# Two-layer adaptive-layernorm transformer, causal attention and feed-forward, over eight sequences

A Trainium2 kernel in raw Bass, and a series of changes to it. Each change is traced through the code, then its result is given.

A Python planner with a rough time model merges fixed item sequences for the 16 units (8 batches by 2 layers) into one list, `ITEMS`. Each engine then walks the whole list and emits only its own share of each item. The object `Place` counts the items already walked, and most wait thresholds are formed from those counts, so semaphores and not the model order the engines. Most matmul results pass through `RING` = 4 PSUM banks guarded by `filled` and `freed`, the score maxima pass through `SMALL` = 3 banks, and the masked exponentials pass through `HELD` = 4 slots of `probs`. Weights, gates and biases are reloaded for every unit by `pre_loads` and `post_loads`, and the residual stream lives in three slots of `x_res`.

## The inputs

The reference program's inputs, by name, type and shape:

~~~text
L0_attn_x: float32 [8, 1024, 256]
L0_attn_W_query: float32 [256, 256]
L0_attn_W_key: float32 [256, 256]
L0_attn_W_value: float32 [256, 256]
L0_attn_W_proj: float32 [256, 256]
L0_attn_b_proj: float32 [256]
L0_ffn_W_r: float32 [256, 256]
L0_ffn_W_k: float32 [256, 256]
L0_ffn_W_v: float32 [256, 256]
L0_ffn_mu_r: float32 [256]
L0_ffn_mu_k: float32 [256]
L0_c: float32 [8, 256]
L0_wmod: float32 [256, 1536]
L1_attn_Wq: float32 [256, 256]
L1_attn_Wk: float32 [256, 256]
L1_attn_Wv: float32 [256, 256]
L1_attn_Wo: float32 [256, 256]
L1_ffn_W: float32 [256, 256]
L1_ffn_b: float32 [256]
L1_ffn_lora_down: float32 [4, 100]
L1_ffn_lora_up: float32 [50, 4]
L1_ffn_down_aux: float32 [100, 256]
L1_ffn_up_aux: float32 [256, 50]
L1_c: float32 [8, 256]
L1_wmod: float32 [256, 1536]
~~~

## The kernel

This version passes the check below. Parts that the changes do not touch are left out, as marked.

~~~python
import numpy as np
import concourse.bass as bass
from concourse import mybir
from contextlib import ExitStack
B, T, D = 8, 1024, 256
H, DH = 16, 16
P = 128
NT = T // P
FC = D // P
GH = 4
NG = H // GH
HPT = P // DH
BANK = 512
RING = 4
SMALL = 3
HELD = 4
BLOCKS = T // BANK
HH = H // 2
LAYERS = 2
EPS = 1e-5
SCALE = 0.25
NEG = -1e30
HALF = P // 2
PAIR_N = GH // 2
CHUNKS = 2
ROW_ALIBI = 3 * DH
N_ALIBI = 3
ROW_MAX = DH
N_MAX = 2
MAX_UNIT = 64.0
BLOCK_OF = ((0, 1, 0), (0, 0, 1))
SAVE_DMAS = 2 * 4
STACK_DMAS = 2 * 3
UNITS = [(0, 0)] + [u for b in range(1, B) for u in ((b, 0), (b - 1, 1))] + [(B - 1, 1)]
N_UNITS = len(UNITS)
STREAMS = 3
V_HALVES = 4
def chained(unit):
    return unit < N_UNITS and UNITS[unit][1] == 1 and UNITS[unit - 2] == (UNITS[unit][0], 0)
def block_tiles(blk):
    return [(kt, max(0, kt * P - blk * BANK)) for kt in range((blk + 1) * BANK // P)]
def is_diagonal(blk, kt):
    return kt >= blk * (BANK // P)
def score_turns(blk):
    out = []
    for kt, q0 in block_tiles(blk):
        n = 1 if BANK - q0 > BANK // 2 else PAIR_N
        out += [(kt, q0, tuple(range(h, h + n))) for h in range(0, PAIR_N, n)]
    return out
MAX_BANKS = (((0, 0, 0), (2, 0, P)), ((1, 0, 0), (5, 1, 2 * P)), ((3, 0, 0),), ((4, 0, 0),), ((4, 1, 0), (6, 1, P)),
             ((5, 0, 0),), ((6, 0, 0),), ((7, 0, 0),), ((7, 1, 0),))
def piece_width(qt, blk):
    return BANK if qt // 4 > blk else (qt % 4 + 1) * P
LN_STEPS = 33
def all_of(kind, unit, *more):
    return [(kind, unit, *more, n) for n in range(4)]
def turned(unit, which):
    return [("turned", unit, which, fc, tb) for fc in range(FC) for tb in range(2)]
def layernorm_items(unit, which):
    return [("ln", unit, which, n) for n in range(LN_STEPS)]
def post_sequence(unit):
    batch, layer = UNITS[unit]
    y, add = all_of("y", unit), all_of("y_add", unit)
    out = [("scale", unit, 0), ("scale", unit, 1)]
    if layer == 0:
        out += all_of("bias", unit) + all_of("proj", unit) + layernorm_items(unit, 1) + turned(unit, 1)
        out += [("mix", unit, fc, tb, part) for tb in range(2) for part in range(3) for fc in range(FC)]
        k, s = ([(kind, unit, ft, tb) for ft in range(FC) for tb in range(2)] for kind in ("key", "square"))
        out += all_of("gate", unit) + [*k[:3], s[0], k[3], *s[1:]]
        out += [y[0], y[1], add[0], y[2], add[1], y[3], add[2], add[3]]
    else:
        out += all_of("proj", unit) + layernorm_items(unit, 1) + all_of("bias", unit) + turned(unit, 1)
        st = all_of("store", unit)
        ld = all_of("x_load", batch + STREAMS) if batch + STREAMS < B else []
        out += [y[0], y[1], add[0], st[0], y[2], add[1], st[1], y[3], *ld[:1], add[2], st[2], *ld[1:2], add[3], st[3],
                *ld[2:]]
    return out + ([("post_loads", unit + 1)] if unit + 1 < N_UNITS else [])
QK_LAGS = (0.0, 0.9107, 2.6000, 2.8000, 7.4551)
def pre_sequence(unit):
    layer = UNITS[unit][1]
    out = layernorm_items(unit, 0) + turned(unit, 0)
    kinds, lags = (("qk", "rope", "sum", "hi", "split"), QK_LAGS) if layer else (("qk", "hi", "split"), QK_LAGS[:3])
    for ft in range(FC):
        steps = sorted(((n + lag, kind, n) for kind, lag in zip(kinds, lags) for n in range(4)), key=lambda x: x[0])
        out += [(kind, unit, ft, n // 2, n % 2) for _, kind, n in steps] + [("parts_save", unit, ft)]
    out += [("value", unit, half, n) for half in range(2) for n in range(2)]
    return out + ([("pre_loads", unit + 1)] if unit + 1 < N_UNITS else [])
HALVED = ("proj", "gate", "y", "key", "qk", "value")
def pe_cost(item):
    return {"proj": 1720, "gate": 1720, "y": 1720, "key": 1720, "qk": 1720, "value": 1740, "rope": 860,
            "turned": 440}.get(item[0], 0)
def step_columns(step):
    return sum(piece_width(qt, blk) for qt, blk, _ in step[4])
def pe_time(item):
    kind = item[0]
    if kind == "score":
        return CHUNKS * len(item[6]) * (BANK - item[5]) * 0.42
    if kind == "context":
        return (BANK - item[5]) * 1.667
    if kind == "max":
        return step_columns(item) * 0.42
    if kind == "half":
        return pe_cost(item[2]) / 2
    return pe_cost(item) / (2 if kind in HALVED else 1)
BURST = 2
PULL = {"score": 0.0400, "context": 0.0246, "max": 0.0400, "pre": 0.0400, "post": 0.0561}
AHEAD = {"score": 0.0100, "context": 0.0100, "max": 0.8411, "pre": 1.1458, "post": 0.0100}
EASE, TURN_COST = 300.0000, 71.8639
SEEN, DMA_NS = 105.4835, 500.0000
ROWS_FIRST = 395.9642
class Model:
    def __init__(self):
        self.free = {"PE": 0.0, "ACT": 0.0, "DVE": 0.0, "POOL": 0.0, "SP": 0.0}
        self.ring, self.small, self.shape = [0.0] * RING, [0.0] * SMALL, None
        self.turn = self.step = 0
        self.ready, self.pipe = {}, 0.0
    def at(self, *keys):
        return max([self.ready.get(k, 0.0) for k in keys], default=0.0)
    def run(self, engine, ready, cost, seen=SEEN):
        begin = max(self.free[engine], ready)
        self.free[engine] = begin + cost
        return begin + cost + seen
    def moved(self, begin, kb, rate=0.130):
        self.pipe = max(self.pipe, begin + 900) + kb / rate
        return self.pipe + 700
    def shape_of(self, item):
        return {"score": 64, "max": 64, "context": 32}.get(item[0], 128)
    def needs(self, item):
        kind, unit = item[0], item[1]
        if kind == "half":
            return max(self.needs(item[2]), self.ring[self.turn % RING])
        if kind == "score":
            g, blk, kt = item[2:5]
            own = self.at(("rows", unit, g)) if (blk, kt) == (0, 0) else 0.0
            return max(own, self.ring[self.turn % RING], self.ring[(self.turn + 1) % RING])
        if kind == "context":
            return max(self.at(("probs", *item[1:5])), self.at("saved") if item[4] == 0 else 0.0)
        if kind == "max":
            return max(self.at(("stack", unit, item[2])), self.small[self.step % SMALL], self.small[(self.step + 1) % SMALL])
        if kind == "rows":
            return max(self.at(("join", unit, item[2])), self.ring[self.turn % RING])
        own = {"proj": [("ctx", unit), ("scale", unit)], "turned": [("xn", unit)], "qk": [("h", unit), ("pre_loads", unit)], "value": [("h", unit)],
               "gate": [("mix", unit)], "key": [("mix", unit)], "y": [("h", unit), ("square", unit), ("scale", unit), ("bias", unit, 3)],
               "rope": [("qk", *item[1:])]}[kind]
        bank = 0.0 if item in self.ready else self.ring[self.turn % RING]
        return max(self.at(*own), bank)
    def other_needs(self, item):
        kind, unit = item[0], item[1]
        if kind == "parts_save":
            return max(self.at(("split", *item[1:], w, tb)) for w in range(2) for tb in range(2)), "SP"
        if kind == "ln":
            if item[3] >= LN_STEPS - NT:
                return self.at("factors"), "ACT"
            return (self.at(("x", UNITS[unit][0])) if item[3] == 0 else self.at("ln") if item[3] >= NT else 0.0), "DVE"
        if kind == "mix":
            return (self.at(("h", unit)), "POOL") if item[4] == 0 else (self.at("diff"), "DVE")
        return {"bias": (self.at(("xn", unit)) if UNITS[unit % N_UNITS][1] else 0.0, "POOL"),
                "square": (self.at(("key", *item[1:])), "POOL"),
                "y_add": (self.at(("y", *item[1:])), "DVE"), "sum": (self.at(("rope", *item[1:])), "POOL"),
                "hi": (self.at(("sum" if UNITS[unit][1] else "qk", *item[1:])), "ACT"),
                "scale": (self.at(("post_loads", unit)), "POOL"), "post_loads": (self.at(("x", UNITS[unit - 1][0])), "SP"),
                "pre_loads": (self.at("v"), "SP"),
                "store": (self.at(("x", UNITS[unit][0])), "SP"), "x_load": (self.at("stored"), "SP"),
                "split": (self.at(("hi", *item[1:])), "POOL")}.get(kind, (0.0, "SP"))
    def other(self, item):
        kind = item[0]
        begin, engine = self.other_needs(item)
        if kind == "ln":
            n = item[3]
            if engine == "ACT":
                self.ready["xn", item[1]] = self.run("ACT", begin, 490)
            elif n < NT:
                self.ready["ln"] = self.run("DVE", begin, 330)
                if n == 0 and item[2] == 0 and UNITS[item[1]][1]:
                    self.moved(self.run("SP", begin, 900), 1024, 0.180)
            else:
                end = self.run("DVE", begin, 600 if n == NT else 77 if n < LN_STEPS - NT else 0, 110)
                self.ready["ln"] = self.ready["factors"] = end
        elif kind == "mix":
            end = self.run(engine, begin, 1220 if engine == "POOL" else 660)
            if engine == "POOL":
                self.ready["diff"] = end
            else:
                self.ready["mix", item[1]] = end
        elif kind in ("bias", "square", "sum", "split"):
            self.ready[("square", item[1]) if kind == "square" else (kind, *item[1:])] = self.run("POOL", begin, 1220)
        elif kind == "y_add":
            batch, layer = UNITS[item[1]]
            self.ready["x", batch] = self.run("DVE", begin, 20 if layer else 600)
        elif kind == "store":
            self.ready["stored"] = self.moved(self.run("SP", begin, 450), 256, 0.180)
        elif kind == "x_load":
            self.ready["x", item[1]] = self.moved(self.run("SP", begin, 450), 256, 0.180)
        elif kind == "hi":
            self.ready[kind, *item[1:]] = self.run("ACT", begin, 490)
        elif kind == "scale":
            self.ready[kind, item[1]] = self.run("POOL", begin, 1220 if item[2] else 2110)
        elif kind == "post_loads":
            self.ready[kind, item[1]] = self.moved(self.run("SP", begin, 2200), 1900, 0.180)
        elif kind == "pre_loads":
            self.ready[kind, item[1]] = self.moved(self.run("SP", begin, 450), 768, 0.180)
        elif kind == "parts_save":
            self.ready[kind, item[1], item[2]] = self.moved(self.run("SP", begin, 3600), 2048, 0.180)
    def bank(self, end):
        self.ring[self.turn % RING] = end
        self.turn += 1
    def play(self, item):
        kind, unit = item[0], item[1]
        begin = max(self.free["PE"], self.needs(item))
        shape = self.shape_of(item)
        if shape != self.shape:
            begin, self.shape = begin + TURN_COST, shape
        if kind == "half":
            self.ready[item[2]] = 0.0
            self.free["PE"] = begin + pe_cost(item[2]) / 2
            return
        if kind == "score":
            g, blk, kt, q0, pairs = item[2:]
            width = (BANK - q0) * len(pairs)
            end = self.free["PE"] = begin + CHUNKS * width * 0.42 + 20
            for _ in range(2):
                done = self.run("ACT", end + SEEN, width * 0.833 + 55)
                self.bank(done)
            if pairs[-1] == PAIR_N - 1:
                self.ready["exp" if is_diagonal(blk, kt) else "probs", *item[1:5]] = done
        elif kind == "context":
            self.free["PE"] = begin + (BANK - item[5]) * 1.667 + 10
            self.ready["context"] = self.free["PE"] + SEEN
        elif kind == "max":
            end = self.free["PE"] = begin + step_columns(item) * 0.42 + 10
            for _ in range(2):
                cost = sum(piece_width(qt, blk) * 1.04 + 75 for qt, blk, _ in item[4])
# ... lines 233 to 251 left out
def max_stream(unit):
    return [("max", unit, g, pair, pieces) for g in range(NG) for pair in range(PAIR_N) for pieces in MAX_BANKS]
def on_pe(item):
    return item[0] in HALVED or item[0] in ("half", "turned", "rope")
# ... lines 256 to 275 left out
    def emit(item, name=None):
        out.append(item)
        seen.add(item)
        if name and item[0] != "x_load":
            kind = item[0]
            own = kind if kind in ("proj", "turned", "ln") else "save" if kind == "parts_save" else None
            for k in {(item[1], own), (item[1], None), *([(item[1], "pe")] if on_pe(item) else [])}:
                pending[name][k] -= 1
    def open_(name, unit, what=None):
        return pending[name].get((unit, what), 0) > 0
# ... lines 286 to 357 left out
    def after(item):
        if item[0] == "save":
            model.ready["saved"] = model.ready["copied", *item[1:4]] = model.run("ACT", model.at("context"), 490)
        elif item[0] == "norm":
            ready = model.at(("copied", *item[1:4])) if item[4] == 0 else model.at("norm")
            model.ready["norm"] = model.run("DVE", ready, (640, 200, 330, 640)[item[4]], 110)
            model.ready["ctx", item[1]] = model.ready["norm"] + 100
        elif item[0] == "mask":
            model.ready["probs", *item[1:5]] = model.run("POOL", model.at(("exp", *item[1:5])), 590)
# ... lines 367 to 403 left out
        def price(option):
            name, item = option
            cost = max(0.0, model.needs(item) - model.free["PE"])
            if model.shape_of(item) != model.shape:
                cost += TURN_COST
            if name == "rows":
                return cost - ROWS_FIRST
            return cost - PULL[name] * (done * all_[name] - taken[name] + AHEAD[name] * all_[name] / N_UNITS)
# ... lines 412 to 442 left out
MODEL = Model()
ITEMS = [("x_load", 0, n) for n in range(4)] + [("pre_loads", 0), ("spill", 0), ("post_loads", 0)]
ITEMS += [("x_load", b, n) for b in range(1, STREAMS) for n in range(4)]
ITEMS += plan(MODEL)
TURN_KINDS = ("score", "rows", "proj", "turned", "gate", "key", "y", "qk", "rope", "value")
# ... lines 448 to 469 left out
CONTEXTS = NG * sum(len(block_tiles(blk)) for blk in range(BLOCKS))
def context_number(unit, g, blk, kt):
    return unit * CONTEXTS + g * (CONTEXTS // NG) + (len(block_tiles(0)) if blk else 0) + kt
class Place:
    def __init__(self):
        self.counts, self.turns, self.normed, self.rows = {}, {}, {}, {}
    def own(self, kind):
        return self.counts.get(kind, 0)
    def now(self, kind, more=0, unit=1):
        return (self.own(kind) + more) * unit
    def turn(self):
        return self.own("turn")
    def slot(self, turn=None):
        return (self.turn() if turn is None else turn) % RING
    def uses(self, turn):
        return turn // RING
    def small(self, parity):
        return (self.own("max") + parity) % SMALL
    def done(self, item):
        if item[0] in TURN_KINDS:
            self.turns[item] = self.turn()
            if item[0] == "score":
                self.turns[item[:5]] = self.turn() + 1
        for k, n in events(item).items():
            self.counts[k] = self.counts.get(k, 0) + n
        if item[0] == "ln" and item[3] == LN_STEPS - 1:
            self.normed[item[1], item[2]] = self.own("normed")
        if item[0] == "rows":
            self.rows[item[1], item[2]] = self.own(f"rows_{item[2] % 2}")
def adaln_program(nc, x, c0, c1, wmod0, wmod1, wqkv, wout, bias, wffn, mu, lora, wbase, rope, rows_c, out):
    f32, f16, bf16, i32 = mybir.dt.float32, mybir.dt.float16, mybir.dt.bfloat16, mybir.dt.int32
    ALU = mybir.AluOpType
    ACT = mybir.ActivationFunctionType
    AX = mybir.AxisListType.X
# ... lines 504 to 506 left out
    image = nc.dram_tensor("image", (2, LAYERS, H, HALF, T), f16, kind="Internal").ap()
    lo_dram = nc.dram_tensor("lo_dram", (2, LAYERS, H, DH, T), f16, kind="Internal").ap()
    gate_dram = nc.dram_tensor("gate_dram", (B, LAYERS, 2 * D), f32, kind="Internal").ap()
    weff_dram = nc.dram_tensor("weff_dram", (P, FC * D), f32, kind="Internal").ap()
    ctx = ExitStack()
    with ctx:
        def sb(name, shape, dt=f32):
            return ctx.enter_context(nc.sbuf_tensor(name, shape, dt))
        def sem(name):
            return ctx.enter_context(nc.semaphore(name))
# ... lines 517 to 576 left out
        big = ctx.enter_context(nc.psum_tensor("big", [P, RING, BANK], f32))
        ctx_ps = ctx.enter_context(nc.psum_tensor("ctx_ps", [P, BANK], f32))
        small = ctx.enter_context(nc.psum_tensor("small", [P, SMALL, BANK], f32))
# ... lines 580 to 621 left out
        def wait_filled(eng, at, more=0):
            eng.wait_ge(filled, at.now("turn", 1 + more))
        def rows_of(parity):
            return slice(parity * HALF, (parity + 1) * HALF)
        def wait_bank(eng, at, more=0):
            turn = at.turn() + more
            eng.wait_ge(freed[at.slot(turn)], at.uses(turn) + 1)
        def wait_emptied(eng, at, turn):
            eng.wait_ge(freed[at.slot(turn)], at.uses(turn) + 2)
        def wait_all_emptied(eng, at, turns):
            for turn in {at.slot(t): t for t in sorted(turns)}.values():
                wait_emptied(eng, at, turn)
        def walk(step):
            at = Place()
            for item in ITEMS:
                step(at, item)
                at.done(item)
# ... lines 639 to 641 left out
        def _(sp):
            def load(dst, src):
                sp.dma_start(dst, src).then_inc(consts_in, 16)
# ... lines 645 to 654 left out
            def step(at, item):
                kind, unit = item[0], item[1]
                batch, layer = UNITS[unit]
                stream = batch % STREAMS
                if kind == "spill":
                    sp.wait_ge(pro_v, 7)
                    sp.dma_start(gate_dram.rearrange("b l n -> b (l n)"), gate_raw).then_inc(gates_out, 16)
                    sp.dma_start(weff_dram, w_lin.rearrange("p c n -> p (c n)")).then_inc(gates_out, 16)
                    sp.wait_ge(gates_out, 32)
                    sp.wait_ge(pro_v, 8)
                    sp.wait_ge(stacks_clear, 2)
                    for w in range(2):
                        for l in range(LAYERS):
                            sp.dma_start(image[w, l, :, ROW_ALIBI:], tail_rows[w * (1 + l)])\
                                .then_inc(rows_in, 16)
                    for parity in range(2):
                        m = parity * HALF + ROW_MAX
                        sp.dma_start(stack_k[m:m + N_MAX, 1], unit_rows[:, 0:HH]).then_inc(rows_in, 16)
                    sp.wait_ge(rows_in, 16 * 6)
                elif kind == "post_loads":
                    if unit:
                        sp.wait_ge(y_added, at.now("y_add"))
                    src = wout[layer].rearrange("(g p) n -> p g n", p=P)
                    sp.dma_start(w_out[:], src).then_inc(post_loaded, 16)
                    if layer == 0:
                        sp.dma_start(w_ffn[:], wffn.rearrange("w (c p) n -> p w c n", p=P)).then_inc(post_loaded, 16)
# ... lines 681 to 683 left out
                    sp.dma_start(gates[:].rearrange("p g n -> p (g n)"), gsrc.broadcast_to([P, 2 * D]))\
                        .then_inc(post_loaded, 16)
                    sp.dma_start(bias_bc[:], bias[layer:layer + 1, :].broadcast_to([P, D])).then_inc(post_loaded, 16)
                elif kind == "pre_loads":
                    if unit:
# ... lines 689 to 694 left out
                elif kind == "parts_save":
# ... lines 696 to 702 left out
                    for w in range(2):
                        for n, s in enumerate(BLOCK_OF[w]):
                            sp.dma_start(image[w, layer, heads, n * DH:(n + 1) * DH], parts[:, w, s])\
                                .then_inc(parts_saved, 16)
                        sp.dma_start(lo_dram[w, layer, heads], parts[:, w, 1]).then_inc(parts_saved, 16)
# ... lines 708 to 731 left out
                elif kind == "store":
                    sp.wait_ge(y_added, at.now("y_add"))
                    n = item[2]
                    sp.dma_start(out[batch].rearrange("(t p) n -> p t n", p=P)[:, 2 * n:2 * n + 2],
                                 x_res[:, stream, 2 * n:2 * n + 2]).then_inc(stored, 16)
                elif kind == "x_load":
                    b, n = item[1], item[2]
                    if b >= STREAMS:
                        sp.wait_ge(stored, at.now("store", 0, 16))
                    sp.dma_start(x_res[:, b % STREAMS, 2 * n:2 * n + 2],
                                 x[b].rearrange("(t p) n -> p t n", p=P)[:, 2 * n:2 * n + 2])\
                        .then_inc(x_loaded[b % STREAMS], 16)
            walk(step)
            sp.wait_ge(stored, 16 * 4 * B)
        @block.gpsimd
        def _(pool):
# ... lines 748 to 760 left out
            def step(at, item):
# ... lines 762 to 764 left out
                if kind == "mask":
                    _, _, g_, blk, kt, q0 = item
                    wait_emptied(pool, at, at.turns["score", unit, g_, blk, kt] - 1)
                    wait_emptied(pool, at, at.turns["score", unit, g_, blk, kt])
                    diag = probs[:, context_number(unit, g_, blk, kt) % HELD, :, q0:q0 + P]
                    g.affine_select(out=diag, in_=diag, compare_op=ALU.is_ge, fill=0.0, base=0,
# ... lines 771 to 787 left out
                elif kind == "mix" and item[4] == 0:
                    _, _, fc, tb, _ = item
                    if (fc, tb) == (0, 0):
                        wait_all_emptied(pool, at, [at.turns["turned", unit, 1, c, k] for c in range(FC) for k in range(2)])
                    to = slice(tb * BANK, (tb + 1) * BANK)
                    g.tensor_tensor(k_act[:, fc, to], hT[:, fc, 1 + tb * BANK:1 + (tb + 1) * BANK], hT[:, fc, to],
                                    ALU.subtract).then_inc(diff_ready, 1)
                elif kind == "square":
                    _, _, ft, tb = item
                    wait_emptied(pool, at, at.turns["key", unit, ft, tb])
                    own = k_act[:, ft, tb * BANK:(tb + 1) * BANK]
                    g.tensor_tensor(own, own, own, ALU.mult).then_inc(squared, 1)
                elif kind == "sum":
                    _, _, ft, w, tb = item
                    own, n = qk32[:, w, tb * BANK:(tb + 1) * BANK], at.own("sum")
                    wait_emptied(pool, at, at.turns["rope", unit, ft, w, tb])
                    pool.wait_ge(rope_cos_ready, at.now("sum", 1))
                    g.tensor_tensor(own, rope_cos[:, n % 2], rope_sin[:, n % 2], ALU.add).then_inc(sum_done, 1)
# ... lines 806 to 811 left out
                elif kind == "rope":
# ... lines 813 to 815 left out
                    n = at.own("rope")
                    wait_emptied(pool, at, at.turns["qk", unit, ft, w, tb])
                    if at.own("sum"):
                        pool.wait_ge(sum_done, at.now("sum"))
# ... lines 820 to 825 left out
        def _(act):
            s = nc.scalar
            act.wait_ge(consts_in, 16 * n_consts)
            s.activation(silu_e, silu_in, ACT.Exp, scale=-1.0).then_inc(silu_exp, 1)
            def step(at, item):
                kind, unit = item[0], item[1]
# ... lines 832 to 854 left out
                elif kind == "turned":
                    _, _, which, fc, tb = item
                    act.wait_ge(modc_ready, at.normed[unit, which])
                    wait_filled(act, at)
                    col = which * 2 + fc
# ... lines 860 to 869 left out
                elif kind == "hi":
# ... lines 871 to 873 left out
                    else:
                        wait_emptied(act, at, at.turns["qk", unit, ft, w, tb])
                    if at.own("parts_save"):
                        act.wait_ge(parts_saved, at.now("parts_save", 0, 16 * SAVE_DMAS))
# ... lines 878 to 892 left out
                elif kind == "gate":
                    n = item[2]
                    wait_filled(act, at)
                    s.activation(r_gate[:, 2 * n:2 * n + 2, :], bank.rearrange("p (t n) -> p t n", t=2), ACT.Tanh,
                                 scale=0.5).then_inc(emptied, 1)
                elif kind == "key":
                    _, _, ft, tb = item
# ... lines 900 to 903 left out
        def _(dve):
# ... lines 905 to 926 left out
            dve.wait_ge(pro_mm, 4)
            v.tensor_copy(gate_raw[:, 0:2 * D], ctx_ps[0:B]).then_inc(v_chain, 1)
            v.tensor_copy(gate_raw[:, 2 * D:], big[0:B, 0, :]).then_inc(v_chain, 1)
            dve.wait_ge(v_chain, 2)
            v.tensor_scalar(gate_neg, gate_raw, -1.0, None, ALU.mult).then_inc(v_chain, 1)
            v.tensor_scalar(gate_sgn, gate_raw, 0.0, 2.0, ALU.is_ge, ALU.mult).then_inc(v_chain, 1)
            dve.wait_ge(v_chain, 4)
            v.tensor_tensor(gate_abs, gate_raw, gate_neg, ALU.max).then_inc(v_chain, 1)
            dve.wait_ge(v_chain, 5)
            v.tensor_scalar(gate_sgn, gate_sgn, -1.0, None, ALU.add).then_inc(v_chain, 1)
            v.tensor_scalar(gate_abs, gate_abs, 0.25, None, ALU.max).then_inc(v_chain, 1)
            dve.wait_ge(v_chain, 7)
            v.tensor_tensor(gate_raw, gate_sgn, gate_abs, ALU.mult).then_inc(pro_v, 1)
            dve.wait_ge(pro_mm, 5)
            ps_mod = small[:, 0, 0:16 * B].rearrange("p (k b) -> p k b", b=B)
            for l in range(LAYERS):
                v.tensor_copy(modT[:, 8 * l:8 * l + 4, :], ps_mod[:, 8 * l:8 * l + 4, :]).then_inc(v_chain, 1)
                v.tensor_scalar_add(modT[:, 8 * l + 4:8 * l + 8, :], ps_mod[:, 8 * l + 4:8 * l + 8, :], 1.0)\
                    .then_inc(v_chain, 1)
            dve.wait_ge(pro_v, 7)
            dve.wait_ge(consts_set, 3)
            v.memset(ctx_ps[:], 0.0).then_inc(v_chain, 1)
            v.memset(mx[:], 3.0 * NEG).then_inc(v_chain, 1)
            dve.wait_ge(v_chain, 13)
            v.memset(hT[:, :, 0:1], 0.0).then_inc(pro_v, 1)
            CHAIN0 = 13
            chain, scaled_at = [0], [CHAIN0]
            def link(at, ins):
                mark(ins)
                linked(at)
            def mark(ins):
                chain[0] += 1
                ins.then_inc(v_chain, 1)
            def linked(at):
                dve.wait_ge(v_chain, CHAIN0 + chain[0])
            def layernorm(at, unit, which, n):
                batch, layer = UNITS[unit]
                own = x_res[:, batch % STREAMS]
                if n == 0:
                    if which:
                        wait_all_emptied(dve, at, [at.turns["proj", unit, k] for k in range(4)])
                    elif layer:
                        dve.wait_ge(y_added, at.now("y_add"))
                    else:
                        dve.wait_ge(x_loaded[batch % STREAMS], at.now(f"x_{batch % STREAMS}", 0, 16))
                    if at.own("normed"):
                        dve.wait_ge(xn_ready, at.now("normed"))
                    if unit:
                        wait_all_emptied(dve, at, [at.turns[i] for i in turned(unit - 1, which)])
                    cols = modT[:, 8 * layer:8 * layer + 8, batch:batch + 1]
                    v.tensor_copy(modc[:, which], cols.rearrange("p k o -> p (k o)")).then_inc(modc_ready, 1)
                if n < NT:
                    ins = v.bn_stats(stats[:, n, :], own[:, n, :])
                    if n == NT - 1:
                        mark(ins)
                    return
                if n >= LN_STEPS - NT:
                    return
                linked(at)
                n -= NT
                if n == 0:
# ... lines 988 to 1008 left out
            def step(at, item):
# ... lines 1010 to 1014 left out
                if kind == "max":
                    _, _, g, pair, pieces = item
                    dve.wait_ge(s_filled, at.now("max", 2))
                    for parity in range(2):
                        for qt, blk, col in pieces:
# ... lines 1020 to 1024 left out
                            else:
                                last = v.tensor_tensor_reduce(
                                    out=held, in0=held, in1=mask[:, BANK - width:],
                                    scale=1.0, scalar=3.0 * NEG, op0=ALU.add, op1=ALU.max, accum_out=to)
                        last.then_inc(s_freed, 1)
                elif kind == "join":
# ... lines 1031 to 1034 left out
                elif kind == "rows":
# ... lines 1036 to 1038 left out
                    wait_filled(dve, at)
                    turned = bank[0:GH * NT, 0:P]
                    link(at, v.tensor_scalar(m_hi[:, g % 2, :], turned, -1.0 / MAX_UNIT, None, ALU.mult))
                    v.scalar_tensor_tensor(out=m_lo[:, g % 2, :], in0=turned, scalar=-1.0 / MAX_UNIT,
                                           in1=m_hi[:, g % 2, :], op0=ALU.mult, op1=ALU.subtract).then_inc(emptied, 1)
                elif kind == "norm":
                    _, _, g, blk, part = item
                    n = unit * NG * BLOCKS + g * BLOCKS + blk + 2
                    own = ctx_b[:].rearrange("p (c r) -> p c r", r=32)
                    pair = ctx_n[:, blk].rearrange("p (c r) -> p c r", r=32)
                    if part == 0:
                        dve.wait_ge(ctx_saved, n)
                        dve.wait_ge(v_chain, scaled_at[0])
                        v.transpose(ctx_b[:], ctx_u[:]).then_inc(u_read, 1)
                    elif part == 1:
                        dve.wait_ge(u_read, n)
                        mark(v.reciprocal(own[:, :, DH:DH + 1], own[:, :, DH:DH + 1]))
                    elif part == 2:
                        linked(at)
                        mark(v.tensor_tensor(pair[:, :, DH * (g % 2):DH * (g % 2 + 1)], own[:, :, 0:DH],
                                             own[:, :, DH:DH + 1].broadcast_to([P, BANK // 32, DH]), ALU.mult))
                        scaled_at[0] = CHAIN0 + chain[0]
                    else:
                        linked(at)
                        v.transpose(ctxT[:, g // 2, blk * BANK:(blk + 1) * BANK], ctx_n[:, blk]).then_inc(ctx_ready, 1)
                elif kind == "proj":
                    n = item[2]
                    if layer == 0 and n == 0:
                        dve.wait_ge(biased, at.now("bias"))
                    wait_filled(dve, at)
                    own = x_res[:, stream, 2 * n:2 * n + 2, :]
                    v.tensor_tensor(own, own, bank.rearrange("p (t n) -> p t n", t=2), ALU.add).then_inc(emptied, 1)
                elif kind == "ln":
                    layernorm(at, unit, item[2], item[3])
                elif kind == "mix":
                    _, _, fc, tb, part = item
                    to = slice(tb * BANK, (tb + 1) * BANK)
# ... lines 1076 to 1084 left out
                elif kind == "y":
# ... lines 1086 to 1088 left out
                    if layer and n == 0:
                        dve.wait_ge(biased, at.now("bias"))
                    wait_filled(dve, at)
                    if layer:
# ... lines 1093 to 1096 left out
                elif kind == "y_add":
                    n = item[2]
                    own = x_res[:, stream, 2 * n:2 * n + 2, :]
                    wait_emptied(dve, at, at.turns["y", unit, n])
                    if layer:
                        dve.sem_inc(y_added, 1)
# ... lines 1103 to 1117 left out
        def _(pe):
# ... lines 1119 to 1145 left out
            def halves(first, second):
                return range(0 if first else 1, 2 if second else 1)
            started = set()
            def feature_turn(at, w, rhs, ft, tb, first, second):
                if first:
                    wait_bank(pe, at)
                for c in halves(first, second):
                    last = te.matmul(big[:, at.slot(), :], w[:, c, ft * P:(ft + 1) * P],
                                     rhs[:, c, tb * BANK:(tb + 1) * BANK], start=(c == 0), stop=(c == FC - 1))
                if second:
                    last.then_inc(filled, 1)
            def token_turn(at, lhs, w, n, first, second):
                if first:
                    wait_bank(pe, at)
                for t in halves(first, second):
                    for c in range(FC):
                        last = te.matmul(big[:, at.slot(), t * D:(t + 1) * D],
                                         lhs[:, c, (n * 2 + t) * P:(n * 2 + t + 1) * P], w[:, c, :],
                                         start=(c == 0), stop=(c == FC - 1))
                if second:
                    last.then_inc(filled, 1)
            def wait_h(at, unit, which):
                wait_all_emptied(pe, at, [at.turns["turned", unit, which, fc, tb] for fc in range(FC) for tb in range(2)])
            def step(at, item):
                kind, unit = item[0], item[1]
# ... lines 1171 to 1216 left out
                elif kind == "context":
# ... lines 1218 to 1223 left out
                    else:
                        wait_emptied(pe, at, at.turns["score", unit, g, blk, kt] - 1)
                        wait_emptied(pe, at, at.turns["score", unit, g, blk, kt])
                    for h in range(GH):
                        last = te.matmul(ctx_ps[32 * h:32 * h + DH + 1, q0:], v_ones[:, (2 * unit + g // 2) % V_HALVES, kt, (g % 2) * GH + h, :],
                                         probs[:, n % HELD, h, q0:], start=(kt == 0), stop=(kt == (blk + 1) * 4 - 1))
                    last.then_inc(pv_done, 1)
                elif kind == "proj":
                    if item[2] == 0 and first:
                        pe.wait_ge(scaled, at.now("scale"))
                        pe.wait_ge(ctx_ready, at.now("ctx_ready"))
                    token_turn(at, ctxT, w_out, item[2], first, second)
                elif kind == "turned":
                    _, _, which, fc, tb = item
                    pe.wait_ge(xn_ready, at.normed[unit, which])
                    wait_bank(pe, at)
                    for j in range(4):
# ... lines 1241 to 1249 left out
                elif kind == "rope":
                    _, _, ft, w, tb = item
                    wait_emptied(pe, at, at.turns["qk", unit, ft, w, tb])
                    wait_bank(pe, at)
                    te.matmul(big[:, at.slot(), :], perm_sb[:], qk32[:, w, tb * BANK:(tb + 1) * BANK],
# ... lines 1255 to 1273 left out
                elif kind == "y":
                    if item[2] == 0 and first:
                        pe.wait_ge(scaled, at.now("scale"))
                        if layer:
                            wait_h(at, unit, 1)
                        else:
                            pe.wait_ge(squared, at.now("square"))
                    token_turn(at, h_all if layer else k_act, w_ffn[:, 2], item[2], first, second)
            walk(step)
def shape_constants():
# ... lines 1284 to 1295 left out
    cos = np.ascontiguousarray(np.tile(np.cos(emb).astype(np.float32).T, (HPT, 1)))
    sin = np.ascontiguousarray(np.tile(np.sin(emb).astype(np.float32).T, (HPT, 1)))
# ... lines 1298 to 1303 left out
def context_rows(w):
    return w.reshape(NG // 2, 2, GH, DH, -1).transpose(0, 2, 1, 3, 4).reshape(H * DH, -1)
def kernel(**inputs):
# ... lines 1307 to 1327 left out
    ap = {k: nc.dram_tensor(k, v.shape, mybir.dt.from_np(v.dtype), kind="ExternalInput").ap() for k, v in arrays.items()}
    out = nc.dram_tensor("out", (B, T, D), mybir.dt.float32, kind="ExternalOutput").ap()
# ... lines 1330 to 1335 left out
~~~

## The check

Each version is built for the chip and then run in the instruction-level simulator with its race detector on. The run must end, and the outputs must be finite and agree with the reference within bounds. A version can fail by a data race (a PSUM bank conflict among them), a semaphore race, a deadlock, NaN or inf, wrong values, a read of memory that it has not written, or a refusal by the build. The simulator fills memory that was never written with NaN and refuses most reads of bytes that still belong to an earlier tile.

## Change 1, to the kernel above

This one passes the check and is taken as given; some later changes start from it.

~~~diff
--- before.py
+++ after.py
@@ -103,11 +103,11 @@
         return pe_cost(item[2]) / 2
     return pe_cost(item) / (2 if kind in HALVED else 1)
 BURST = 2
-PULL = {"score": 0.0400, "context": 0.0246, "max": 0.0400, "pre": 0.0400, "post": 0.0561}
-AHEAD = {"score": 0.0100, "context": 0.0100, "max": 0.8411, "pre": 1.1458, "post": 0.0100}
-EASE, TURN_COST = 300.0000, 71.8639
-SEEN, DMA_NS = 105.4835, 500.0000
-ROWS_FIRST = 395.9642
+PULL = {"score": 0.0100, "context": 0.0100, "max": 0.0100, "pre": 0.0100, "post": 0.0100}
+AHEAD = {"score": 0.0100, "context": 0.0100, "max": 0.5000, "pre": 1.0000, "post": 0.0100}
+EASE, TURN_COST = 300.0, 95.0
+SEEN, DMA_NS = 200.0, 500.0
+ROWS_FIRST = 400.0
 class Model:
     def __init__(self):
         self.free = {"PE": 0.0, "ACT": 0.0, "DVE": 0.0, "POOL": 0.0, "SP": 0.0}
~~~

## Change 2, on top of change 1

~~~diff
--- before.py
+++ after.py
@@ -75,7 +75,7 @@
         out += [y[0], y[1], add[0], st[0], y[2], add[1], st[1], y[3], *ld[:1], add[2], st[2], *ld[1:2], add[3], st[3],
                 *ld[2:]]
     return out + ([("post_loads", unit + 1)] if unit + 1 < N_UNITS else [])
-QK_LAGS = (0.0, 0.9107, 2.6000, 2.8000, 7.4551)
+QK_LAGS = (0.0, 1.2, 2.6, 2.8, 4.7)
 def pre_sequence(unit):
     layer = UNITS[unit][1]
     out = layernorm_items(unit, 0) + turned(unit, 0)
@@ -140,7 +140,7 @@
         if kind == "rows":
             return max(self.at(("join", unit, item[2])), self.ring[self.turn % RING])
         own = {"proj": [("ctx", unit), ("scale", unit)], "turned": [("xn", unit)], "qk": [("h", unit), ("pre_loads", unit)], "value": [("h", unit)],
-               "gate": [("mix", unit)], "key": [("mix", unit)], "y": [("h", unit), ("square", unit), ("scale", unit), ("bias", unit, 3)],
+               "gate": [("mix", unit)], "key": [("mix", unit)], "y": [("h", unit), ("square", unit)],
                "rope": [("qk", *item[1:])]}[kind]
         bank = 0.0 if item in self.ready else self.ring[self.turn % RING]
         return max(self.at(*own), bank)
@@ -188,9 +188,9 @@
             batch, layer = UNITS[item[1]]
             self.ready["x", batch] = self.run("DVE", begin, 20 if layer else 600)
         elif kind == "store":
-            self.ready["stored"] = self.moved(self.run("SP", begin, 450), 256, 0.180)
+            self.ready["stored"] = self.run("SP", begin, 450, 2500)
         elif kind == "x_load":
-            self.ready["x", item[1]] = self.moved(self.run("SP", begin, 450), 256, 0.180)
+            self.ready["x", item[1]] = self.run("SP", begin, 450, 2500)
         elif kind == "hi":
             self.ready[kind, *item[1:]] = self.run("ACT", begin, 490)
         elif kind == "scale":
~~~

The change sets new `QK_LAGS`, drops `scale` and `bias` from the model's needs of `y`, and gives `store` and `x_load` a fixed modelled latency. Two things are to be checked: whether the `rope_cos` and `rope_sin` slots are rewritten only after the `sum` that reads them, and whether the `y` matmuls still wait on `scaled` for `w_ffn` whatever `Model.needs` says.

`sum` number n reads `rope_cos[:, n % 2]` and `rope_sin[:, n % 2]`, so `rope` n + 2 reuses what `sum` n reads. `pre_sequence` sorts by `n + lag`: the `rope` items stand at 1.2, 2.2, 3.2, 4.2 and the `sum` items at 2.6, 3.6, 4.6, 5.6. `rope` 2 at 3.2 is behind `sum` 0 at 2.6, `rope` 3 at 4.2 is behind `sum` 1 at 3.6, and the next `ft` begins behind all four. The Pool's `pool.wait_ge(sum_done, at.now("sum"))` therefore counts the needed `sum`. The wait that guards `rope_sin` is left out, but in the kernel above the same `rope` items stand behind the same `sum` items (2.9107 behind 2.6, 3.9107 behind 3.6), so a count of `sum` items taken there is unchanged.

`Model.needs` returns a time that only the planner uses. The PE emits `pe.wait_ge(scaled, at.now("scale"))` at the first `y`, and `post_sequence` puts both `scale` items at its head, so the count includes both. Later `y` turns stand behind that wait on the same queue. The new latencies of `store` and `x_load` change modelled times only.

Verdict: it passes the check.

Result: the version passed the check.

## Change 3, to the kernel above

~~~diff
--- before.py
+++ after.py
@@ -140,7 +140,7 @@
         if kind == "rows":
             return max(self.at(("join", unit, item[2])), self.ring[self.turn % RING])
         own = {"proj": [("ctx", unit), ("scale", unit)], "turned": [("xn", unit)], "qk": [("h", unit), ("pre_loads", unit)], "value": [("h", unit)],
-               "gate": [("mix", unit)], "key": [("mix", unit)], "y": [("h", unit), ("square", unit), ("scale", unit), ("bias", unit, 3)],
+               "gate": [("mix", unit)], "key": [("mix", unit)], "y": [("h", unit), ("square", unit)],
                "rope": [("qk", *item[1:])]}[kind]
         bank = 0.0 if item in self.ready else self.ring[self.turn % RING]
         return max(self.at(*own), bank)
@@ -188,9 +188,9 @@
             batch, layer = UNITS[item[1]]
             self.ready["x", batch] = self.run("DVE", begin, 20 if layer else 600)
         elif kind == "store":
-            self.ready["stored"] = self.moved(self.run("SP", begin, 450), 256, 0.180)
+            self.ready["stored"] = self.run("SP", begin, 450, 2500)
         elif kind == "x_load":
-            self.ready["x", item[1]] = self.moved(self.run("SP", begin, 450), 256, 0.180)
+            self.ready["x", item[1]] = self.run("SP", begin, 450, 2500)
         elif kind == "hi":
             self.ready[kind, *item[1:]] = self.run("ACT", begin, 490)
         elif kind == "scale":
~~~

The change removes `scale` and `bias` from the model's needs of `y` and models `store` and `x_load` with a fixed latency instead of the shared pipe. Two things are to be checked: whether the emitted waits on `scaled` and `biased` order `y` independently of the model, and whether an `x_load` into a reused `x_res` stream still waits on `stored` for its earlier contents.

`Model.needs` gives the planner a time and emits nothing. At the first `y` the PE emits `pe.wait_ge(scaled, at.now("scale"))`, and both `scale` items head the unit's sequence, so both are in the count. In layer 1 the DVE emits `dve.wait_ge(biased, at.now("bias"))` at `y` 0, and the four `bias` items are listed before `turned`, hence before `y`. In layer 0 the same wait stands at `proj` 0, behind its four `bias` items.

An `x_load` with `b >= STREAMS` emits `sp.wait_ge(stored, at.now("store", 0, 16))`. The layer 1 list has `st[0]` and `st[1]` before `ld[0]`, `st[2]` before `ld[1]`, and `st[3]` before `ld[2]` and `ld[3]`. Load n overwrites the `2 * n:2 * n + 2` part of `x_res` that store n reads, and batch b + 3 falls in the stream of batch b. Each store adds 16, so the threshold demands every listed store in full. Each store first waits on `y_added`, which puts the DVE's last use earlier still.

Verdict: it passes the check.

Result: the version passed the check.

## Change 4, on top of change 1

~~~diff
--- before.py
+++ after.py
@@ -75,7 +75,7 @@
         out += [y[0], y[1], add[0], st[0], y[2], add[1], st[1], y[3], *ld[:1], add[2], st[2], *ld[1:2], add[3], st[3],
                 *ld[2:]]
     return out + ([("post_loads", unit + 1)] if unit + 1 < N_UNITS else [])
-QK_LAGS = (0.0, 0.9107, 2.6000, 2.8000, 7.4551)
+QK_LAGS = (0.0, 1.2, 2.6, 2.8, 4.7)
 def pre_sequence(unit):
     layer = UNITS[unit][1]
     out = layernorm_items(unit, 0) + turned(unit, 0)
@@ -665,7 +665,7 @@
                     sp.wait_ge(stacks_clear, 2)
                     for w in range(2):
                         for l in range(LAYERS):
-                            sp.dma_start(image[w, l, :, ROW_ALIBI:], tail_rows[w * (1 + l)])\
+                            sp.dma_start(image[w, l, :, ROW_ALIBI:], tail_rows[min(2 * w + l, 1 + w)])\
                                 .then_inc(rows_in, 16)
                     for parity in range(2):
                         m = parity * HALF + ROW_MAX
~~~

The change sets new `QK_LAGS` and indexes `tail_rows` with `min(2 * w + l, 1 + w)` instead of `w * (1 + l)` when `spill` fills `image`. Two things are to be checked: whether each pair `(w, l)` receives the `tail_rows` entry prepared for that operand and layer, and whether `hi` and `split` write `parts` only after the earlier `parts_save` DMAs have read it.

In the version it starts from, `w * (1 + l)` gives entry 0 for (0, 0) and (0, 1), entry 1 for (1, 0) and entry 2 for (1, 1). That version's scores are right, so the three entries are prepared for this table: one shared by both layers of operand 0, and one per layer of operand 1. `min(2 * w + l, 1 + w)` gives 0, 1, 2, 2. Operand 0 of layer 1 now gets operand 1's layer 0 rows, and operand 1 of layer 0 gets its layer 1 rows.

These fill rows 48 to 63 of the 64-row `image`. `parts_save` rewrites only rows 0 to 47, three blocks of 16, so it does not replace them. Four DMAs are still issued, and `sp.wait_ge(rows_in, 16 * 6)` is met.

`hi` waits for `at.now("parts_save", 0, 16 * SAVE_DMAS)`, 128 per item, matching eight DMAs of 16. `split` sits at lag 4.7 behind `hi` at 2.8, or 2.6 behind 1.2 in layer 0. The order is kept, but the positional rows of the scores are wrong.

Verdict: it gives wrong values.

Result: the version gave wrong values.

~~~text
output 0 (8, 1024, 256): relative error 7.980e-02 (under 2e-2 is asked for); farthest at (2, 599, 190): -11.575263977050781 for 34.373390197753906
~~~

## Change 5, to the kernel above

~~~diff
--- before.py
+++ after.py
@@ -61,9 +61,10 @@
 def post_sequence(unit):
     batch, layer = UNITS[unit]
     y, add = all_of("y", unit), all_of("y_add", unit)
-    out = [("scale", unit, 0), ("scale", unit, 1)]
+    out = [("scale", unit, 0)]
     if layer == 0:
         out += all_of("bias", unit) + all_of("proj", unit) + layernorm_items(unit, 1) + turned(unit, 1)
+        out += [("scale", unit, 1)]
         out += [("mix", unit, fc, tb, part) for tb in range(2) for part in range(3) for fc in range(FC)]
         k, s = ([(kind, unit, ft, tb) for ft in range(FC) for tb in range(2)] for kind in ("key", "square"))
         out += all_of("gate", unit) + [*k[:3], s[0], k[3], *s[1:]]
~~~

The change takes `("scale", unit, 1)` out of the common head of `post_sequence` and places it after the `turned` items of the layer 0 branch. Two things are to be checked: whether the `w_ffn` weights that `y` reads in a layer 1 unit are scaled by `gates`, and whether the `scaled` wait before a layer 0 `y` covers the moved item.

`gates` holds two halves of D columns per unit, and the two `scale` items serve the two gated products: `proj` with `w_out` and `y` with `w_ffn[:, 2]`. The list now opens with `("scale", unit, 0)` alone, and `("scale", unit, 1)` is appended only under `if layer == 0:`. The `else` branch has no such item. A layer 1 unit therefore emits one `scale`, and its `y` reads `w_ffn[:, 2]` without a gate. The gate cannot already be in the loaded weights: `weff_dram` has shape `(P, FC * D)` with no batch index, while `gate_dram` is `(B, LAYERS, 2 * D)`.

In layer 0 the moved item follows `turned` and precedes `mix`, `gate` and `y`. At the first `y`, `pe.wait_ge(scaled, at.now("scale"))` counts it, so layer 0 is ordered and gated. In layer 1 the same wait counts only items that exist, so it is met without blocking. All eight layer 1 units add an ungated feed-forward term, and the outputs are wrong.

Verdict: it gives wrong values.

Result: the version gave wrong values.

~~~text
output 0 (8, 1024, 256): relative error 3.328e+00 (under 2e-2 is asked for); farthest at (4, 649, 237): 672.8572387695312 for -149.2876739501953
~~~

## Change 6, on top of change 1

~~~diff
--- before.py
+++ after.py
@@ -75,7 +75,7 @@
         out += [y[0], y[1], add[0], st[0], y[2], add[1], st[1], y[3], *ld[:1], add[2], st[2], *ld[1:2], add[3], st[3],
                 *ld[2:]]
     return out + ([("post_loads", unit + 1)] if unit + 1 < N_UNITS else [])
-QK_LAGS = (0.0, 0.9107, 2.6000, 2.8000, 7.4551)
+QK_LAGS = (0.0, 1.2, 2.6, 2.8, 4.7)
 def pre_sequence(unit):
     layer = UNITS[unit][1]
     out = layernorm_items(unit, 0) + turned(unit, 0)
@@ -1057,7 +1057,6 @@
                         linked(at)
                         mark(v.tensor_tensor(pair[:, :, DH * (g % 2):DH * (g % 2 + 1)], own[:, :, 0:DH],
                                              own[:, :, DH:DH + 1].broadcast_to([P, BANK // 32, DH]), ALU.mult))
-                        scaled_at[0] = CHAIN0 + chain[0]
                     else:
                         linked(at)
                         v.transpose(ctxT[:, g // 2, blk * BANK:(blk + 1) * BANK], ctx_n[:, blk]).then_inc(ctx_ready, 1)
~~~

The change sets new `QK_LAGS` and deletes the update of `scaled_at[0]` after the multiply of `norm`, leaving part 0's `v_chain` wait at `CHAIN0`. Two things are to be checked: whether that multiply has finished reading `ctx_b` before the next part 0 transpose overwrites it, and whether the new lags keep each `split` behind the `hi` it depends on.

Part 2 of `norm` multiplies `own[:, :, 0:DH]`, a view of `ctx_b`, and marks `v_chain`. Part 0 of the next `norm` overwrites `ctx_b` with `v.transpose(ctx_b[:], ctx_u[:])`. Its two waits are `ctx_saved`, which tells of `ctx_u`, and `dve.wait_ge(v_chain, scaled_at[0])`. With the assignment gone, `scaled_at[0]` stays at `CHAIN0` = 13, which the prologue has already reached, so the wait never includes a multiply.

Part 3 has a `linked(at)`, but it builds `ctxT[:, g // 2, ...]` from both halves of `ctx_n[:, blk]`, which are complete only after an odd group. After an even group's multiply the next part 0 follows, and no line requires a chain wait between. Both run on the DVE, but the Trainium skill's page "VectorE: DVE Perf Modes" calls its DRAIN a start-to-start gap and not a data fence. The overwrite of `ctx_b` is unordered against the multiply's read.

The lags are harmless: `split` at 4.7 follows `hi` at 2.8, and in layer 0 2.6 follows 1.2.

Verdict: it fails with a data race.

Result: the version failed with a data race.

~~~text
RaceCondition: Single-core race (core 0)
WRITE(ctx_b) without proper synchronization with prior op READ(ctx_b) which is DVE instruction #7077, but this WRITE is only synchronized with DVE instructions through #7076.
Prior Instruction I-20147 : DVE TensorTensor wait:S[v_chain]>=855 out=[dt.float32@ctx_n_set+512:[[1024, 128], [32, 16], [1, 16]]] in=[dt.float32@ctx_b_set:[[512, 128], [32, 16], [1, 16]], dt.float32@ctx_b_set+16:[[512, 128], [32, 16], [0, 16]]] op=AluOpType.mult  update:S[v_chain]++1
Current Instruction I-20150 : DVE StreamTranspose wait:S[v_chain]>=13 out=[dt.float32@ctx_b_set:[[512, 128], [1, 512]]] in=[dt.float32@ctx_u_set:[[512, 128], [1, 512]]]  update:S[u_read]++1
~~~

## Change 7, to the kernel above

~~~diff
--- before.py
+++ after.py
@@ -1057,7 +1057,6 @@
                         linked(at)
                         mark(v.tensor_tensor(pair[:, :, DH * (g % 2):DH * (g % 2 + 1)], own[:, :, 0:DH],
                                              own[:, :, DH:DH + 1].broadcast_to([P, BANK // 32, DH]), ALU.mult))
-                        scaled_at[0] = CHAIN0 + chain[0]
                     else:
                         linked(at)
                         v.transpose(ctxT[:, g // 2, blk * BANK:(blk + 1) * BANK], ctx_n[:, blk]).then_inc(ctx_ready, 1)
~~~

The change deletes the assignment to `scaled_at[0]` after the multiply of `norm`, so part 0 always waits for `v_chain` to reach `CHAIN0`. Two things are to be checked: whether `linked(at)` in the last part orders the multiply's read of `ctx_b` before the next transpose into it, and whether `ITEMS` always finishes one `norm` before starting the next.

`linked(at)` waits for `CHAIN0 + chain[0]`, and part 2 marks its multiply, so a part 3 issued behind that multiply does wait for its read of `ctx_b`. But part 3 writes `ctxT[:, g // 2, ...]` from `ctx_n[:, blk]`, whose two halves are filled by an even and an odd group. It has a whole pair only after the odd one. An even group's `norm` ends with its multiply, and no `linked(at)` of its own follows.

Suppose `ITEMS` does finish that `norm` before the next one. Then the DVE issues the multiply and later `v.transpose(ctx_b[:], ctx_u[:])`. The transpose waits for `ctx_saved`, which concerns `ctx_u`, and for `dve.wait_ge(v_chain, scaled_at[0])`. `scaled_at[0]` now stays at 13, passed in the prologue. List order gives issue order only, and the skill's VectorE page states that the DRAIN between DVE ops is not a data-visibility fence. No printed line makes another chain wait fall between, so the overwrite of `ctx_b` races with the multiply that reads it.

Verdict: it fails with a data race.

Result: the version failed with a data race.

~~~text
RaceCondition: Single-core race (core 0)
WRITE(ctx_b) without proper synchronization with prior op READ(ctx_b) which is DVE instruction #2547, but this WRITE is only synchronized with DVE instructions through #2546.
Prior Instruction I-14893 : DVE TensorTensor wait:S[v_chain]>=322 out=[dt.float32@ctx_n_set+512:[[1024, 128], [32, 16], [1, 16]]] in=[dt.float32@ctx_b_set:[[512, 128], [32, 16], [1, 16]], dt.float32@ctx_b_set+16:[[512, 128], [32, 16], [0, 16]]] op=AluOpType.mult  update:S[v_chain]++1
Current Instruction I-14901 : DVE StreamTranspose wait:S[v_chain]>=13 out=[dt.float32@ctx_b_set:[[512, 128], [1, 512]]] in=[dt.float32@ctx_u_set:[[512, 128], [1, 512]]]  update:S[u_read]++1
~~~
